# A change to a kernel

A Trainium2 kernel in raw Bass. Each change is traced through the code before it is run; then its result is given, and at the end why.

## The inputs

The reference program's inputs, by name, type and shape:

~~~text
L0_attn_x: float32 [4, 1024, 256]
L0_attn_l_q1: float32 [8]
L0_attn_l_k1: float32 [8]
L0_attn_l_q2: float32 [8]
L0_attn_l_k2: float32 [8]
L0_attn_wq: float32 [512, 256]
L0_attn_wk: float32 [512, 256]
L0_attn_wv: float32 [256, 256]
L0_attn_wo: float32 [256, 256]
L0_ffn_router_weight: float32 [8, 256]
L0_ffn_router_bias: float32 [8]
L0_ffn_gate_up_proj: float32 [8, 256, 512]
L0_ffn_gate_up_proj_bias: float32 [8, 512]
L0_ffn_down_proj: float32 [8, 256, 256]
L0_ffn_down_proj_bias: float32 [8, 256]
~~~

## The kernel

This version passes the check below. Parts that the changes do not touch are left out, as marked.

~~~python
import math
from contextlib import ExitStack
import concourse.bass as bass
from concourse import mybir
F32 = mybir.dt.float32
F32R = mybir.dt.float32r
BF16 = mybir.dt.bfloat16
U32 = mybir.dt.uint32
I32 = mybir.dt.int32
ALU = mybir.AluOpType
ACT = mybir.ActivationFunctionType
AX = mybir.AxisListType
B, S, D = 4, 1024, 256
NH, DH = 8, 32
T = B * S
E, I, LIMIT, ALPHA = 8, 256, 7.0, 1.702
# ... lines 17 to 22 stand in the diff
CT = CH // P
NCH = T // CH
QT = S // P
MASKED = -1.0e30
QKT = 2 * 2 * NH * DH // P
NIT = B * NH // 2
NQ = 2 * QT
TOP_K = 2
SLOT_TILES = T * TOP_K // P + E
KB_UNIT = 4
def credited(it, per, event):
    return (it + 1) * per + event + 1
NP = QT
# ... lines 36 to 39 left out
def long_q(p):
    return QT - 1 - p % (NP // 2)
# ... lines 42 to 75 left out
def absent(it, p):
    return isinstance(it, int) and (it == 0 and p < 0 or it == NIT - 1 and p >= NP)
def build(nc, x, wqk, wv, wo, lam, rw, rb, gu, gub, dn, dnb, out):
    with ExitStack() as ctx:
        def sb(name, shape, dt=F32, where=ctx):
            return where.enter_context(nc.sbuf_tensor(name, shape, dt))
        def sem(name):
            return ctx.enter_context(nc.semaphore(name))
        q_parts = nc.dram_tensor("q_parts", (NIT, 2, P, S), F32, kind="Internal").ap()
        k_parts = nc.dram_tensor("k_parts", (NIT, 2, P, S), F32, kind="Internal").ap()
        xn_dram = nc.dram_tensor("xn_dram", (T, D), F32, kind="Internal").ap()
        ids_dram = nc.dram_tensor("ids_dram", (SLOT_TILES * P, ID_WORDS), I32, kind="Internal").ap()
        y_dram = nc.dram_tensor("y_dram", (Y_ROWS, D), F32, kind="Internal").ap()
# ... lines 89 to 94 left out
        sum_strips = sb("sum_strips", [P, 2, 2, DH])
        VO = sb("VO", [P, NIT, QT, 2 * DH])
        d1_all = sb("d1_all", [P, B * NH, QT])
        lam_in = sb("lam_in", [P, 4, NH])
        lam_w = sb("lam_w", [P, 2, NH])
        lam_s = sb("lam_s", [P, 8])
        neg_lam = lam_s[:, 6:7]
        wo_sb = sb("wo_sb", [P, HC, D])
        weight = sb("weight", [P, T // P, TOP_K])
# ... lines 104 to 107 left out
        xs_first = sb("xs_first", [P, D])
# ... lines 109 to 117 left out
        before = routing(E * E).rearrange("p (e f) -> p e f", e=E)
# ... lines 119 to 130 left out
        def load_head(sp, it, u, Q, K):
            rows = slice(u * 2 * DH, (u + 1) * 2 * DH)
            for g in range(4):
                qp = q_parts[it, g % 2, rows, :].rearrange("(m d) t -> d m t", m=2)
                kp = k_parts[it, g // 2, rows, :].rearrange("(m d) t -> d m t", m=2)
                sp.dma_start(Q[g * DH:(g + 1) * DH, :, :].bitcast(F32), qp).then_inc(qk_loaded[u], 16)
                sp.dma_start(K[g * DH:(g + 1) * DH, :, :].bitcast(F32), kp).then_inc(qk_loaded[u], 16)
# ... lines 138 to 142 left out
        with ExitStack() as ph:
            wqk_sb = sb("wqk_sb", [P, HC, QKT * P], where=ph)
            wv_sb = sb("wv_sb", [P, HC, D + E], where=ph)
# ... lines 146 to 151 left out
            cmp = sb("cmp", [P, QT * E * E], where=ph)
            ranks = sb("ranks", [P, 3, QT, E], where=ph)
# ... lines 154 to 157 left out
            X = [sb(f"X{h}", [P, CT, D], where=ph) for h in range(2)]
            XN = [sb(f"XN{h}", [P, CT, D], where=ph) for h in range(2)]
# ... lines 160 to 203 left out
            with nc.Block(no_gpsimd_drain=True) as block:
                @block.gpsimd
                def _(pool):
# ... lines 207 to 241 left out
                    nc.gpsimd.tensor_scalar(count_128, count_f[:, 0:T // P], float(P), None, ALU.mult
                                            ).then_inc(consts_done, 1)
                @block.sync
                def _(sp):
# ... lines 246 to 249 left out
                    sp.dma_start(wv_sb[:, :, 0:D], wv.rearrange("(c p) n -> p c n", p=P)).then_inc(w_loaded, 16)
                    sp.dma_start(wv_sb[:, :, D:], rw.rearrange("(c p) n -> p c n", p=P)).then_inc(w_loaded, 16)
# ... lines 252 to 254 left out
                    xn_v = xn_dram.rearrange("(c t p) d -> c p t d", c=NCH, p=P)
# ... lines 256 to 267 left out
                    with sp.Fori(0, B - 1) as b:
# ... lines 269 to 283 left out
                def _(dve):
# ... lines 285 to 290 left out
                    def variance(b, h):
# ... lines 292 to 302 left out
                        nc.vector.tensor_scalar(ve[:], mv[:, :, 1], LN_EPS, None, ALU.add).then_inc(var_ready, 1)
                    def inverse_deviation(b, h):
# ... lines 305 to 307 left out
                        nc.vector.reciprocal(rs[:], sd[:]).then_inc(ln_step, 1)
                        dve.wait_ge(ln_step, credited(b, 2 * LN_OPS, base + 8))
                        nc.vector.tensor_tensor(nt[:], rs[:], rs[:], ALU.mult).then_inc(ln_step, 1)
                        dve.wait_ge(ln_step, credited(b, 2 * LN_OPS, base + 9))
                        nc.vector.tensor_tensor(nt[:], nt[:], ve[:], ALU.mult).then_inc(ln_step, 1)
                        dve.wait_ge(ln_step, credited(b, 2 * LN_OPS, base + 10))
                        nc.vector.tensor_scalar(nt[:], nt[:], -0.5, 1.5, ALU.mult, ALU.add).then_inc(ln_step, 1)
                        dve.wait_ge(ln_step, credited(b, 2 * LN_OPS, base + 11))
                        nc.vector.tensor_tensor(rs[:], rs[:], nt[:], ALU.mult).then_inc(ln_step, 1)
                    def normalise(b, h):
                        b, h = b + h // 2, h % 2
                        dve.wait_ge(ln_step, credited(b, 2 * LN_OPS, h * LN_OPS + 12))
                        dve.wait_ge(xn_stored[h], 16 * (b + 1))
                        dve.wait_ge(xnT_bank, credited(b, 4, 2 * h + 1 - 4))
                        for i in range(CT):
                            last = nc.vector.tensor_scalar(XN[h][:, i, :], X[h][:, i, :], mv[:, i, 0:1],
                                                           rs[:, i:i + 1], ALU.subtract, ALU.mult)
                        last.then_inc(xn_ready, 1)
# ... lines 326 to 332 left out
                    def rank(b):
# ... lines 334 to 338 left out
                        tiles = bass.ds(b * QT, QT)
                        dve.wait_ge(logits_ready, credited(b, 8, 7))
                        own = logits[:, tiles, :].unsqueeze(3).broadcast_to([P, QT, E, E])
                        other = logits[:, tiles, :].unsqueeze(2).broadcast_to([P, QT, E, E])
                        c4 = cmp[:, 0:QT * E * E].rearrange("p (t e f) -> p t e f", e=E, f=E)
                        c3 = cmp[:, 0:QT * E * E].rearrange("p (t k) -> p t k", t=QT)
                        then(nc.vector.tensor_tensor(c4, other, own, ALU.is_equal))
                        then(nc.vector.tensor_tensor(c3, c3, before.rearrange("p e f -> p (e f)").unsqueeze(1)
                                                     .broadcast_to([P, QT, E * E]), ALU.mult))
                        then(nc.vector.tensor_reduce(ranks[:, 0], c4, AX.X, ALU.add))
                        then(nc.vector.tensor_tensor(c4, other, own, ALU.is_gt))
                        then(nc.vector.tensor_reduce(ranks[:, 1], c4, AX.X, ALU.add))
                        then(nc.vector.tensor_tensor(ranks[:, 2], ranks[:, 0], ranks[:, 1], ALU.add))
# ... lines 352 to 354 left out
                        nc.vector.tensor_tensor(chosen_b[:, tiles, :], chosen[:, 0, tiles, :],
                                                chosen[:, 1, tiles, :], ALU.add).then_inc(chosen_ready, 1)
                        ck = cmp[:, 0:TOP_K * QT * E].rearrange("p (k t e) -> p k t e", k=TOP_K, e=E)
                        for k in range(TOP_K):
                            then(nc.vector.tensor_tensor(ck[:, k], chosen[:, k, tiles, :], logits[:, tiles, :],
                                                         ALU.mult))
                        then(nc.vector.tensor_reduce(top[:, 0:2, tiles], ck, AX.X, ALU.add))
                    def low_parts(b, h, tiles, then_normalise=False):
                        for i in tiles:
                            dve.wait_ge(hi_ready, credited(b, 2 * QKT, h * QKT + i))
                            scale = 1.0 / math.sqrt(DH) if i < QKT // 2 else 1.0
                            nc.vector.scalar_tensor_tensor(
                                out=PARTS[i][:, 1, :], in0=qkbank[i % 4], scalar=scale,
                                in1=PARTS[i][:, 0, :].bitcast(F32), op0=ALU.mult, op1=ALU.subtract
                            ).then_inc(lo_ready, 1)
                            if then_normalise and i in NORMALISE_AFTER:
                                (variance, inverse_deviation, normalise)[NORMALISE_AFTER.index(i)](b, h + 1)
                    def add_bias(b, h, tiles=range(CT)):
                        for i in tiles:
                            dve.wait_ge(v_ready, credited(b, 8, 4 * h + i))
                            nc.vector.tensor_tensor(logits[:, bass.ds(b * QT + h * CT + i, 1), :],
                                                    vbank[i % 2][:, D:D + E].unsqueeze(1),
                                                    rb_sb[:].unsqueeze(1), ALU.add).then_inc(logits_ready, 1)
                    variance(0, 0)
                    inverse_deviation(0, 0)
                    normalise(0, 0)
# ... lines 381 to 390 left out
                    nc.vector.tensor_tensor(lam_w[:], lam_in[:, 0:4:2, :], lam_in[:, 1:4:2, :], ALU.mult
                                            ).then_inc(lam_step, 1)
                    dve.wait_ge(lam_step, 1)
                    nc.vector.tensor_reduce(lam_s[:, 0:2], lam_w[:], AX.X, ALU.add).then_inc(lam_step, 1)
                    with dve.Fori(0, B - 1) as b:
# ... lines 396 to 417 left out
                    tokens, tiles, first, end, first_slot = (per_e[:, i] for i in range(5))
                    then(nc.vector.tensor_reduce(tokens, bank7[:, 0:NT * E].rearrange("p (t e) -> p e t", e=E), AX.X,
                                                 ALU.add))
                    low_parts(B - 1, 1, range(QKT // 2, QKT // 2 + 2))
                    ce = rcmp[:, 0:E * NT].rearrange("p (e t) -> p e t", e=E)
                    then(nc.vector.tensor_tensor(ce, tokens.unsqueeze(2).broadcast_to([P, E, NT]),
                                                 count_128.unsqueeze(1).broadcast_to([P, E, NT]), ALU.is_gt))
                    then(nc.vector.tensor_reduce(tiles, ce, AX.X, ALU.add))
                    cf = rcmp[:, 0:E * E].rearrange("p (e f) -> p e f", e=E)
                    then(nc.vector.tensor_tensor(cf, before, tiles.unsqueeze(1).broadcast_to([P, E, E]), ALU.mult))
                    then(nc.vector.tensor_reduce(first, cf, AX.X, ALU.add))
                    then(nc.vector.tensor_tensor(end, first, tiles, ALU.add))
                    nc.vector.tensor_scalar(first_slot, first, float(P), None, ALU.mult)
                    low_parts(B - 1, 1, range(QKT // 2 + 2, QKT))
                    cs = rcmp[:, 0:SLOT_TILES * E].rearrange("p (s e) -> p s e", e=E)
                    then(nc.vector.tensor_tensor(cs, end.unsqueeze(1).broadcast_to([P, SLOT_TILES, E]),
                                                 count_f.unsqueeze(2).broadcast_to([P, SLOT_TILES, E]), ALU.is_le))
                    then(nc.vector.tensor_reduce(rcmp[:, SLOT_TILES * E:], cs, AX.X, ALU.add))
# ... lines 436 to 441 left out
                    then(nc.vector.tensor_scalar(top[:, 3], top[:, 4], 1.0, None, ALU.add))
                    then(nc.vector.reciprocal(weight[:, :, 0], top[:, 3]))
                    then(nc.vector.tensor_tensor(weight[:, :, 1], weight[:, :, 0], top[:, 4], ALU.mult))
# ... lines 445 to 448 left out
                    nc.vector.tensor_scalar(neg_lam, lam_s[:, 4:5], -L_INIT, None, ALU.add
                                            ).then_inc(lam_step, 1)
                @block.scalar
                def _(act):
# ... lines 453 to 457 left out
                    def deviation(b, h):
                        b, h = b + h // 2, h % 2
                        act.wait_ge(var_ready, credited(b, 2, h))
                        nc.scalar.activation(sd[:], ve[:], ACT.Sqrt).then_inc(std_ready, 1)
# ... lines 462 to 473 left out
                    def high_parts(b, h, tiles, more=False):
                        for i in tiles:
                            act.wait_ge(qk_bank, credited(b, 2 * QKT, h * QKT + i))
                            act.wait_ge(parts_stored[i], 16 * (2 * b + h + 1))
                            scale = 1.0 / math.sqrt(DH) if i < QKT // 2 else 1.0
                            nc.scalar.mul(PARTS[i][:, 0, :], qkbank[i % 4], scale).then_inc(hi_ready, 1)
                            if i == NORMALISE_AFTER[1] and more:
                                deviation(b, h + 1)
                    def values_out(b, h, tiles=range(CT)):
                        for i in tiles:
                            act.wait_ge(v_bank, credited(b, 8, 4 * h + i))
                            nc.scalar.copy(VO[:, bass.ds(b * (NH // 2), NH // 2), h * CT + i, :],
                                           vbank[i % 2][:, 0:D].rearrange("p (j d) -> p j d", d=2 * DH)
                                           ).then_inc(v_ready, 1)
                    def chunk(b, h):
                        high_parts(b, h, range(QKT), more=True)
# ... lines 490 to 498 left out
                    with act.Fori(0, B - 1) as b:
# ... lines 500 to 509 left out
                def _(pe):
# ... lines 511 to 538 left out
                    def values(b, h, tiles=range(CT)):
                        pe.wait_ge(xnT_ready, credited(b, 4, 2 * h + 1))
                        for i in tiles:
                            pe.wait_ge(logits_ready, credited(b, 8, 4 * h + i - 2))
                            for c in range(HC):
                                last = nc.tensor.matmul(vbank[i % 2][:, 0:D + E],
# ... lines 545 to 554 left out
                    with pe.Fori(0, B - 1) as b:
# ... lines 556 to 567 left out
        dn_sb = sb("dn_sb", [P, HC, E, D])
        dnb_sb = sb("dnb_sb", [P, E, D])
        with ExitStack() as ph:
            Qs = [Qs_first, sb("Qs_second", [P, 2, S], F32R, where=ph)]
            Ks = [Ks_first, sb("Ks_second", [P, 2, S], F32R, where=ph)]
            Vj = [sb(f"Vj{u}", [P, QT, DH], where=ph) for u in range(2)]
# ... lines 574 to 576 left out
            Ob = [sb(f"Ob{i}", [P, P + 2 * DH], where=ph) for i in range(2)]
            dsum = [sb(f"dsum{u}", [P, QT, 2], where=ph) for u in range(2)]
            nmax = sb("nmax", [P, 2 * NQ], where=ph)
            sort_slot = sb("sort_slot", [P, NP // 2, TOP_K], U32, where=ph)
            sort_id = xs_first[:, D - NP * ID_WORDS:].bitcast(I32).rearrange(
# ... lines 582 to 585 left out
            d1_kept = sem("d1_kept")
# ... lines 587 to 598 left out
            short_exped = sem("short_exped")
# ... lines 600 to 622 left out
            def run_pairs(eng, ahead, frame):
                for p in range(-ahead, NP):
                    frame(0, p)
                with eng.Fori(1, NIT - 1) as it:
                    for p in range(NP):
                        frame(it, p)
                for p in range(NP):
                    frame(NIT - 1, p)
            with nc.Block(no_gpsimd_drain=True) as block:
                @block.sync
                def _(sp):
# ... lines 634 to 640 left out
                    def load_expert(e):
                        one = bass.ds(e, 1)
# ... lines 643 to 647 left out
                    with sp.Fori(0, FREE_EXPERTS) as it:
# ... lines 649 to 652 left out
                    with sp.Fori(FREE_EXPERTS, E) as it:
# ... lines 654 to 656 left out
                    with sp.Fori(E, SORT_ITS + 2) as it:
# ... lines 658 to 663 left out
                    with sp.Fori(SORT_ITS + 2, NIT - 1) as it:
# ... lines 665 to 667 left out
                def _(pool):
                    pool.sem_inc(vj_ready, 2)
                    pool.sem_inc(d1_kept, 2)
                    def copy_v(it, u):
                        pool.wait_ge(pv_done, credited(it, NP, NP // 2 * (u + 1) - 1 - NP))
                        nc.gpsimd.tensor_copy(Vj[u][:].unsqueeze(1), VO[:, bass.ds(it, 1), :, u * DH:(u + 1) * DH]
                                              ).then_inc(vj_ready, 1)
                    def keep_rows(it, p):
# ... lines 676 to 682 left out
                        nc.gpsimd.tensor_copy(
                            VO[:, bass.ds(of, 1), lo:hi + 1:hi - lo, h * DH:(h + 1) * DH],
# ... lines 685 to 695 left out
                    def double(src, span):
                        nc.gpsimd.tensor_copy(run[1 - src][:, 0:span, :], run[src][:, 0:span, :])
                        then(nc.gpsimd.tensor_tensor(run[1 - src][:, span:, :], run[src][:, span:, :],
                                                     run[src][:, 0:NT - span, :], ALU.add))
                    def slots_of_tokens():
                        then(nc.gpsimd.tensor_tensor(run[0][:], run[1][:], pre, ALU.add))
                        then(nc.gpsimd.tensor_tensor(run[1][:], run[0][:],
                                                     first_slot.unsqueeze(1).broadcast_to([P, NT, E]), ALU.add))
                    def slots_chosen():
                        for k in range(TOP_K):
                            then(nc.gpsimd.tensor_tensor(ck[:, k], chosen[:, k], run[1][:], ALU.mult))
                    def slots_kept():
                        cv = rcmp[:, 0:TOP_K * NT * E].rearrange("p (v e) -> p v e", e=E)
                        then(nc.gpsimd.tensor_tensor(cv[:, :, 0:4], cv[:, :, 0:4], cv[:, :, 4:8], ALU.add))
                        then(nc.gpsimd.tensor_tensor(cv[:, :, 0:2], cv[:, :, 0:2], cv[:, :, 2:4], ALU.add))
                        then(nc.gpsimd.tensor_tensor(cv[:, :, 0:1], cv[:, :, 0:1], cv[:, :, 1:2], ALU.add))
# ... lines 712 to 728 left out
                    def sort_ids(it, p):
                        if p == 0:
                            if not isinstance(it, int):
                                pool.wait_ge(ids_sorted, 16 * NP * (it - 1))
                            tiles = bass.ds((it - 1) * (NP // 2), NP // 2)
                            nc.gpsimd.tensor_copy(sort_slot[:], slot_of[:, tiles, :]).then_inc(row_slot_ready, 1)
                            nc.gpsimd.tensor_copy(sort_id, row_ids[:, tiles, :].unsqueeze(3).broadcast_to(
# ... lines 736 to 739 left out
                        for n in SORT_AT.get(p, ()):
                            i, k = n // TOP_K, n % TOP_K
                            pool.indirect_dma_start(ids_dram, bass.IndirectOffsetOnAxis(sort_slot[:, i, k:k + 1], 0),
                                                    sort_id[:, i, k, :], None).then_inc(ids_sorted, 16)
                    def tokens_of_slots():
                        pool.wait_ge(rows_known, 16)
                        for i, (row, token) in enumerate(((slot_rows, slot_tokens), (slot_tokens, slot_tokens))):
                            past = xs_first[:, 0:SLOT_TILES].bitcast(I32)
                            nc.gpsimd.tensor_scalar(past, row[:], T, T, ALU.is_ge, ALU.mult).then_inc(tokens_step, 1)
# ... lines 749 to 751 left out
                    def keep_d1(it, u):
# ... lines 753 to 755 left out
                        nc.gpsimd.tensor_copy(d1_all[:, bass.ds(it * 2 + u, 1), :],
                                              dsum[u][:, :, 0].unsqueeze(1)).then_inc(d1_kept, 1)
                    def iteration(it, after):
                        for p in range(NP):
# ... lines 760 to 765 left out
                            after(it, p)
# ... lines 767 to 769 left out
                    def first_rows(it, p):
                        if p == 1:
                            tokens_of_slots()
                            pool.indirect_dma_start(xs_first[:], None, xn_dram, bass.IndirectOffsetOnAxis(
# ... lines 774 to 777 left out
                    with pool.Fori(2, SORT_ITS + 1) as it:
                        iteration(it, sort_ids)
                    with pool.Fori(SORT_ITS + 1, NIT - 1) as it:
                        iteration(it, nothing)
                    iteration(NIT - 1, first_rows)
                    keep_rows(NIT - 1, NP)
# ... lines 784 to 824 left out
                def sum_rows(p):
                    return nc.tensor.matmul(ob[:, P:P + 2 * DH], Ob[p % 2][:, 0:P],
                                            sum_strips[:, layout(p), :, :].rearrange("p m d -> p (m d)"),
                                            start=True, stop=True, skip_group_check=True)
                def values(it, p):
# ... lines 830 to 839 left out
                    for first, final, g, k, i, kb in strips(p):
                        last = nc.tensor.matmul(
                            ob[DH * g:DH * (g + 1), 0:P], Vj[head][:, kb, :],
                            AT[unit(p, k) % 6][:, i * P:(i + 1) * P], start=first, stop=final,
                            tile_position=(0, DH * g), skip_group_check=True)
                    last.then_inc(pv_done, 1)
                @block.tensor
                def _(pe):
# ... lines 848 to 861 left out
                    pe.wait_ge(o_out, credited(NIT - 1, NP, NP - 1))
                    sum_rows(NP - 1).then_inc(pv_done, 1)
                def exp_long(it, p, m):
# ... lines 865 to 870 left out
                    if m == 0:
                        nc.scalar.wait_ge(turned, credited(it, UNITS, unit(p - LONG_PR, LONG1)))
                        if p % (NP // 2) == 0:
                            nc.scalar.wait_ge(d1_kept, credited(it, 2, head - 2))
                    nc.scalar.activation(long_probs(p)[:, m, 0:N], long_slot[m][:, 0:N], ACT.Exp,
                                         bias=nmax[:, 4 * p + m:4 * p + m + 1], scale=1.0,
                                         accum_out=dsum[head][:, q, m:m + 1]).then_inc(long_exped, 1)
                def exp_short(it, p, m):
# ... lines 879 to 886 left out
                    nc.scalar.activation(short_probs(p)[:, m, 0:N], short_at(p, m)[:, 0:N], ACT.Exp,
                                         bias=nmax[:, 4 * p + 2 + m:4 * p + 3 + m], scale=1.0,
# ... lines 889 to 898 left out
                def out_rows(it, p):
# ... lines 900 to 904 left out
                    nc.scalar.copy(Ob[p % 2][:], ob[:, 0:P + 2 * DH]).then_inc(o_out, 1)
                @block.scalar
                def _(act):
# ... lines 908 to 921 left out
                    act.wait_ge(pv_done, credited(NIT - 1, NP, NP))
                    act.wait_ge(o_kept, credited(NIT - 1, NP, NP - 2))
                    nc.scalar.copy(Ob[0][:, P:], ob[:, P:P + 2 * DH]).then_inc(o_out, 1)
# ... lines 925 to 948 left out
                def inverse(it, p):
# ... lines 950 to 954 left out
                    nc.vector.reciprocal(rec[:, 2 * p:2 * p + 2], both(dsum[head_of(p)][:, :, 1], p)
                                         ).then_inc(rec_done, 1)
                def ratio(it, p):
# ... lines 958 to 961 left out
                    nc.vector.scalar_tensor_tensor(out=coef[:, 2 * p:2 * p + 2],
                                                   in0=both(dsum[head_of(p)][:, :, 0], p), scalar=neg_lam,
                                                   in1=rec[:, 2 * p:2 * p + 2], op0=ALU.mult, op1=ALU.mult
                                                   ).then_inc(coef_done, 1)
                def combine_long(it, p):
# ... lines 967 to 972 left out
                    nc.vector.scalar_tensor_tensor(
                        out=probs[:, 0, 0:N], in0=probs[:, 1, 0:N], scalar=coef[:, 2 * p + 1:2 * p + 2],
                        in1=probs[:, 0, 0:N], op0=ALU.mult, op1=ALU.add).then_inc(long_combined, 1)
                def combine_short(it, p):
# ... lines 977 to 982 left out
                    nc.vector.scalar_tensor_tensor(
                        out=probs[:, 0, 0:N], in0=probs[:, 1, 0:N], scalar=coef[:, 2 * p:2 * p + 1],
                        in1=probs[:, 0, 0:N], op0=ALU.mult, op1=ALU.add).then_inc(short_combined, 1)
                @block.vector
                def _(dve):
# ... lines 988 to 990 left out
                    dve.sem_inc(coef_done, NP)
                    dve.sem_inc(long_combined, NP)
                    dve.sem_inc(short_combined, NP)
                    def frame(it, p):
                        max_short(it, p + 1, 1)
                        max_long(it, p + 2, 0)
                        inverse(it, p + 1)
                        combine_short(it, p)
                        ratio(it, p + 1)
                        max_short(it, p + 2, 0)
# ... lines 1001 to 1006 stand in the diff
            hid = [sb(f"hid{u}", [P, 2 * I], where=ph) for u in range(2)]
            gate_tanh = [sb(f"gate_tanh{u}", [P, I], where=ph) for u in range(2)]
            glu = [sb(f"glu{u}", [P, I], where=ph) for u in range(2)]
            up = [sb(f"up{u}", [P, I], where=ph) for u in range(2)]
            act_in = [sb(f"act_in{u}", [P, I], where=ph) for u in range(2)]
            act_T = [sb(f"act_T{u}", [P, HC, P], where=ph) for u in range(2)]
            ys = [sb(f"ys{u}", [P, D], where=ph) for u in range(2)]
            xs_turned = sem("xs_turned")
            xsT_ready = sem("xsT_ready")
            hid_bank = sem("hid_bank")
# ... lines 1017 to 1034 left out
            with nc.Block(no_gpsimd_drain=True) as block:
                @block.gpsimd
                def _(pool):
                    def rows_in(n):
                        pool.wait_ge(xs_turned, seen(n // 2 - 1, n % 2))
                        pool.indirect_dma_start(xs[n % 2][:], None, xn_dram, bass.IndirectOffsetOnAxis(
                            slot_tokens[:, n:n + 1], 0)).then_inc(xs_loaded[n % 2], 16)
                    def results_out(n):
                        pool.wait_ge(y_ready, seen(n // 2, n % 2))
                        pool.indirect_dma_start(y_dram, bass.IndirectOffsetOnAxis(slot_rows[:, n:n + 1], 0),
                                                ys[n % 2][:], None).then_inc(y_stored[n % 2], 16)
                    pool.indirect_dma_start(xs[1][:], None, xn_dram, bass.IndirectOffsetOnAxis(
                        slot_tokens[:, 1:2], 0)).then_inc(xs_loaded[1], 16)
                    for u in range(2):
# ... lines 1049 to 1058 stand in the diff
                    registers = [eng.alloc_register(f"expert{n}") for n in range(4)]
                    def load(i):
                        eng.load(registers, expert_rows[0:1, bass.ds(i, 1), :].rearrange("p o n -> p (o n)"))
                        return [bass.RuntimeValue.of_register_unchecked(r, min_val=0, max_val=E - 1)
                                for r in registers]
                    return load
                def there(it, n):
                    return not isinstance(it, int) or 0 <= 2 * it + n < SLOT_TILES
                def run_steps(eng, step, load=None):
                    load = load or (lambda it: None)
                    step(0, 0, load(0))
                    with eng.Fori(0, NIT3 - 2) as it:
# ... lines 1071 to 1086 left out
                def gate_and_up(it, n, experts_of):
# ... lines 1088 to 1093 left out
                    for c in range(HC):
                        last = nc.tensor.matmul(hbank[u], xsT[u][:, c, :],
                                                gu_sb[:, c, bass.ds(e, 1), :].rearrange("p o n -> p (o n)"),
# ... lines 1097 to 1108 left out
                def down(it, n, experts_of):
# ... lines 1110 to 1115 left out
                    for c in range(HC):
                        last = nc.tensor.matmul(ybank[u][:, 0:D], act_T[u][:, c, :],
                                                dn_sb[:, c, bass.ds(e, 1), :].rearrange("p o n -> p (o n)"),
# ... lines 1119 to 1143 left out
                def gate_curve(it, n):
# ... lines 1145 to 1149 left out
                    nc.scalar.activation(gate_tanh[u][:], hid[u][:, 0:I], ACT.Tanh, scale=ALPHA / 2
# ... lines 1151 to 1171 left out
                def hidden(it, n, experts_of):
# ... lines 1173 to 1177 left out
                    nc.vector.tensor_tensor(hid[u][:], hbank[u],
                                            gub_sb[:, bass.ds(e, 1), :].rearrange("p o n -> p (o n)"), ALU.add
# ... lines 1180 to 1187 left out
                def activate(it, n):
# ... lines 1189 to 1192 left out
                    nc.vector.scalar_tensor_tensor(out=glu[u][:], in0=gate_tanh[u][:], scalar=1.0,
                                                   in1=hid[u][:, 0:I], op0=ALU.add, op1=ALU.mult
# ... lines 1195 to 1200 left out
                    nc.vector.scalar_tensor_tensor(out=act_in[u][:], in0=up[u][:], scalar=1.0, in1=glu[u][:],
                                                   op0=ALU.add, op1=ALU.mult).then_inc(act_ready, 1)
                def output(it, n, experts_of):
# ... lines 1204 to 1209 left out
                    nc.vector.scalar_tensor_tensor(out=ys[u][:], in0=ybank[u][:, 0:D], scalar=0.5,
                                                   in1=dnb_sb[:, bass.ds(e, 1), :].rearrange("p o n -> p (o n)"),
                                                   op0=ALU.mult, op1=ALU.add).then_inc(y_ready, 1)
# ... lines 1213 to 1216 left out
                    load = expert_loader(dve)
                    hidden(0, 0, load(0))
                    gate(0, 0)
                    def step(it, n, e):
                        activate(it, n)
                        hidden(it, n + 1, e)
                        gate(it, n + 1)
                        output(it, n - 1, e)
                    run_steps(dve, step, load)
        with ExitStack() as ph:
# ... lines 1227 to 1234 stand in the diff
            On = sb("On", [P, CT, D], where=ph)
            OnT = sb("OnT", [P, CT, HC, P], where=ph)
            ff = [sb(f"ff{h}", [P, CT, D], where=ph) for h in range(2)]
            ft = [sb(f"ft{h}", [P, CT, D], where=ph) for h in range(2)]
            xr_loaded = [sem(f"xr_loaded{h}") for h in range(2)]
# ... lines 1240 to 1250 stand in the diff
            att_bank = sem("att_bank")
            ff_half = sem("ff_half")
            ff_ready = sem("ff_ready")
            ft_ready = sem("ft_ready")
            silu_ready = sem("silu_ready")
            gated = sem("gated")
            res_ready = sem("res_ready")
            stored = [sem(f"stored{h}") for h in range(2)]
# ... lines 1259 to 1265 stand in the diff
                    x_v = x.rearrange("(b h t p) d -> b h p t d", b=B, h=2, p=P)
                    out_v = out.rearrange("(b h t p) d -> b h p t d", b=B, h=2, p=P)
                    y_v = y_dram[0:TOP_K * T, :].rearrange("(k b h t p) d -> k b h p t d", k=TOP_K, b=B, h=2, p=P)
                    def load_y(b, h):
                        for k in range(TOP_K):
                            sp.dma_start(yg[h][:, :, k, :], y_v[k, b, h]).then_inc(y_loaded[h], 16)
                    def load_x(b, h):
                        sp.dma_start(xr[h][:], x_v[b, h]).then_inc(xr_loaded[h], 16)
                    def store(b, h):
                        sp.wait_ge(res_ready, credited(b, 2, h))
# ... lines 1276 to 1279 left out
                    with sp.Fori(0, B - 1) as b:
                        for h in range(2):
                            sp.wait_ge(ff_ready, credited(b, 2, h))
                            load_y(b + 1, h)
                            store(b, h)
                            sp.wait_ge(stored[h], 16 * (b + 1))
                            load_x(b + 1, h)
                    for h in range(2):
                        store(B - 1, h)
                    for h in range(2):
# ... lines 1290 to 1314 stand in the diff
                        pe.sem_inc(s, 4)
                    def project(b, h):
                        pe.wait_ge(on_ready, credited(b, 4, 2 * h + 1))
                        for k in range(2):
                            pe.wait_ge(onT_ready, credited(b, 4, 2 * h + k - 2))
                            for t in range(HT):
                                for c in range(HC):
                                    n = t * HC + c
                                    last = nc.tensor.transpose(tbank[k][:, n * P:(n + 1) * P],
                                                               On[:, k * HT + t, c * P:(c + 1) * P], ident[:])
                            last.then_inc(on_turned, 1)
                        pe.wait_ge(gated, credited(b, 2, h - 1))
                        for k in range(2):
                            pe.wait_ge(onT_ready, credited(b, 4, 2 * h + k))
                            for t in range(HT):
                                for c in range(HC):
                                    last = nc.tensor.matmul(wbank[k][:, t * D:(t + 1) * D],
                                                            OnT[:, k * HT + t, c, :], wo_sb[:, c, :],
                                                            start=(c == 0), stop=(c == HC - 1))
                            last.then_inc(att_bank, 1)
                    with pe.Fori(0, B) as b:
                        for h in range(2):
                            project(b, h)
# ... lines 1338 to 1348 stand in the diff
                        act.wait_ge(picked, credited(b, 2, h))
                        for i in range(CT):
# ... lines 1351 to 1361 stand in the diff
                    def turned_out(b, h):
                        act.wait_ge(att_bank, credited(b, 4, 2 * h - 1))
                        for k in range(2):
                            act.wait_ge(on_turned, credited(b, 4, 2 * h + k))
# ... lines 1366 to 1409 stand in the diff
                            last = nc.vector.scalar_tensor_tensor(
# ... lines 1411 to 1419 stand in the diff
                                to = On[:, :, j * 2 * DH:(j + 1) * 2 * DH].rearrange(
                                    "p t (a c) -> p t a c", c=GROUP)
                                o4 = VO[:, bass.ds(b * (NH // 2) + j, 1), h * CT:(h + 1) * CT, :].rearrange(
                                    "p o t (a c) -> p (o t) a c", c=GROUP)
                                r4 = root[:, j, :].rearrange("p (t a) -> p t a", t=CT).unsqueeze(3).broadcast_to(
                                    [P, CT, 2 * DH // GROUP, GROUP])
                                last = nc.vector.tensor_tensor(to, o4, r4, ALU.mult)
                            last.then_inc(on_ready, 1)
                    def finish(b, h):
                        dve.wait_ge(ft_ready, credited(b, 2, h))
                        nc.vector.scalar_tensor_tensor(out=ft[h][:], in0=ft[h][:], scalar=1.0, in1=ff[h][:],
                                                       op0=ALU.add, op1=ALU.mult).then_inc(silu_ready, 1)
                        dve.wait_ge(silu_ready, credited(b, 2, h))
                        for k in range(2):
                            dve.wait_ge(att_bank, credited(b, 4, 2 * h + k))
                            part = ft[h][:, k * HT:(k + 1) * HT, :].rearrange("p t d -> p (t d)")
                            last = nc.vector.tensor_tensor(part, part, wbank[k][:], ALU.mult)
                        last.then_inc(gated, 1)
# ... lines 1438 to 1444 stand in the diff
    import numpy as np
    import concourse.bacc as bacc
    from concourse.bass_utils import run_bass_kernel_spmd
    def heads(w):
        return np.asarray(w).reshape(2, NH, DH, D).transpose(3, 1, 0, 2).reshape(D, 2 * NH * DH)
    arrays = {
        "x": np.asarray(L0_attn_x).reshape(T, D),
        "wqk": np.concatenate([heads(L0_attn_wq), heads(L0_attn_wk)], axis=1),
        "wv": np.asarray(L0_attn_wv).T,
        "wo": np.asarray(L0_attn_wo).T,
# ... lines 1455 to 1457 left out
        "gu": np.asarray(L0_ffn_gate_up_proj).reshape(E, D, I, 2).transpose(1, 0, 3, 2).reshape(D, E, 2 * I),
# ... lines 1459 to 1466 left out
    out = nc.dram_tensor("out", (T, D), F32, kind="ExternalOutput").ap()
    build(nc, *args, out)
    r = run_bass_kernel_spmd(nc, [arrays], core_ids=[0])
    return r.results[0]["out"].reshape(B, S, D)
~~~

## The check

Each version is built for the chip and then run in the instruction-level simulator with its race detector on. The run must end, and the outputs must be finite and agree with the reference within bounds. A version can fail by a data race, a semaphore race, a deadlock, NaN or inf, wrong values, a read of memory that it has not written, or a refusal by the build. The simulator fills memory that was never written with NaN and refuses most reads of bytes that still belong to an earlier tile.

## Change 1, to the kernel above

~~~diff
--- before.py
+++ after.py
@@ -17,6 +17,7 @@
 L_INIT = 0.8 - 0.6 * math.exp(-0.3 * 1)
 LN_EPS, RMS_EPS = 1e-5, 1e-6
 GROUP = DH // NH
+HALF_GAIN = math.sqrt(GROUP) * (1.0 - L_INIT) / 2
 P = 128
 HC = D // P
 CH = 512
@@ -1001,6 +1002,8 @@
                         max_long(it, p + 2, 1)
                         combine_long(it, p + 1)
                     run_pairs(dve, 2, frame)
+        eps_all = sb("eps_all", [P, NCH, CT * NH])
+        eps_step = sem("eps_step")
         with ExitStack() as ph:
             xs = [xs_first, sb("xs_second", [P, D], where=ph)]
             xsT = [sb(f"xsT{u}", [P, HC, P], where=ph) for u in range(2)]
@@ -1049,10 +1052,23 @@
                         pool.dma_start(ys[u][:], xn_dram[0:P, :]).then_inc(y_stored[u], 16)
                     for n in range(2, AHEAD):
                         rows_in(n)
+                    def eps_terms(c):
+                        d1 = d1_all[:, c // 2 * NH:(c // 2 + 1) * NH, c % 2 * CT:(c % 2 + 1) * CT].rearrange(
+                            "p (j u) t -> p j u t", u=2)
+                        nc.gpsimd.tensor_tensor(eps_all[:, c, :].rearrange("p (j t u) -> p j u t", t=CT, u=2),
+                                                d1, d1, ALU.mult).then_inc(eps_step, 1)
+                        if c == NCH - 1:
+                            pool.wait_ge(eps_step, NCH)
+                            nc.gpsimd.tensor_scalar(eps_all[:], eps_all[:], GROUP * RMS_EPS / HALF_GAIN ** 2, None, ALU.mult
+                                                    ).then_inc(eps_step, 1)
                     for n in range(SLOT_TILES):
                         if n + AHEAD < SLOT_TILES:
                             rows_in(n + AHEAD)
                         results_out(n)
+                        if n == 0:
+                            pool.wait_ge(d1_kept, credited(NIT - 1, 2, 1))
+                        if n < NCH:
+                            eps_terms(n)
                     for u in range(2):
                         pool.wait_ge(y_stored[u], 16 * (NIT3 + 1))
                 def expert_loader(eng):
@@ -1227,8 +1243,7 @@
             xr = [sb(f"xr{h}", [P, CT, D], where=ph) for h in range(2)]
             yg = [sb(f"yg{h}", [P, CT, TOP_K, D], where=ph) for h in range(2)]
             yw = [sb(f"yw{h}", [P, CT, TOP_K], where=ph) for h in range(2)]
-            d1x = sb("d1x", [P, NH, CT], where=ph)
-            d1e = sb("d1e", [P, NH // 2, CT, 2], where=ph)
+            minus_half = sb("minus_half", [P, 1], where=ph)
             sq = sb("sq", [P, NH // 2, CT * 2 * DH], where=ph)
             square_sum = sb("square_sum", [P, NH // 2, CT * 2 * DH // GROUP], where=ph)
             root = sb("root", [P, NH // 2, CT * 2 * DH // GROUP], where=ph)
@@ -1240,11 +1255,9 @@
             picked = sem("picked")
             y_loaded = [sem(f"y_loaded{h}") for h in range(2)]
             sq_ready = sem("sq_ready")
-            d1_step = sem("d1_step")
             summed = sem("summed")
             ms_ready = sem("ms_ready")
             root_ready = sem("root_ready")
-            recip_ready = sem("recip_ready")
             on_ready = sem("on_ready")
             on_turned = sem("on_turned")
             onT_ready = sem("onT_ready")
@@ -1259,7 +1272,6 @@
             tbank = [bank[2][:, 0:CH], bank[2][:, CH:]]
             wbank = [bank6, bank7]
             HT = CT // 2
-            half_gain = math.sqrt(GROUP) * (1.0 - L_INIT) / 2
             with nc.Block(no_gpsimd_drain=True) as block:
                 @block.sync
                 def _(sp):
@@ -1290,25 +1302,37 @@
                         sp.wait_ge(stored[h], 16 * B)
                 @block.gpsimd
                 def _(pool):
-                    pool.sem_inc(picked, 2)
-                    with pool.Fori(0, B) as b:
+                    for s in (picked, ms_ready, root_ready):
+                        pool.sem_inc(s, 2)
+                    def pick(b, h):
+                        pool.wait_ge(ff_ready, credited(b, 2, h - 2))
+                        c = b * QT + h * CT
+                        nc.gpsimd.tensor_copy(yw[h][:], weight[:, bass.ds(c, CT), :]).then_inc(picked, 1)
+                    def inverse_root(b, h):
+                        pool.wait_ge(summed, credited(b, 2, h))
+                        per_head = square_sum[:].rearrange("p j (n a) -> p (j n) a", a=DH // GROUP)
+                        nc.gpsimd.tensor_tensor(
+                            per_head, per_head, eps_all[:, bass.ds(2 * b + h, 1), :].rearrange("p o n -> p (o n)")
+                            .unsqueeze(2).broadcast_to([P, CT * NH, DH // GROUP]), ALU.add).then_inc(ms_ready, 1)
+                        pool.wait_ge(ms_ready, credited(b, 2, h))
+                        pool.wait_ge(on_ready, credited(b, 4, 2 * h - 1))
+                        nc.gpsimd.tensor_tensor(root[:].rearrange("p j a -> p (j a)"),
+                                                square_sum[:].rearrange("p j a -> p (j a)"),
+                                                minus_half[:].broadcast_to([P, CT * D // GROUP]), ALU.pow
+                                                ).then_inc(root_ready, 1)
+                    nc.gpsimd.memset(minus_half[:], -0.5).then_inc(eps_step, 1)
+                    pool.wait_ge(eps_step, NCH + 2)
+                    for h in range(2):
+                        pick(0, h)
+                    inverse_root(0, 0)
+                    with pool.Fori(0, B - 1) as b:
                         for h in range(2):
-                            pool.wait_ge(ff_ready, credited(b, 2, h - 2))
-                            c = b * QT + h * CT
-                            nc.gpsimd.tensor_copy(yw[h][:], weight[:, bass.ds(c, CT), :]).then_inc(picked, 1)
+                            inverse_root(b + (h + 1) // 2, (h + 1) % 2)
+                            pick(b + 1, h)
+                    inverse_root(B - 1, 1)
                 def outputs(b, h):
                     return VO[:, bass.ds(b * (NH // 2), NH // 2), h * CT:(h + 1) * CT, :].rearrange(
                         "p j t d -> p j (t d)")
-                def run_chunks(eng, first, second):
-                    def batch(b, more):
-                        for h in range(2):
-                            if more or h == 0:
-                                first(b + (h + 1) // 2, (h + 1) % 2)
-                            second(b, h)
-                    first(0, 0)
-                    with eng.Fori(0, B - 1) as b:
-                        batch(b, True)
-                    batch(B - 1, False)
                 @block.tensor
                 def _(pe):
                     for s in (on_turned, att_bank):
@@ -1338,11 +1362,11 @@
                 @block.scalar
                 def _(act):
                     act.sem_inc(onT_ready, 4)
-                    for s in (sq_ready, ff_half, root_ready, ft_ready):
+                    for s in (sq_ready, ff_half, ft_ready):
                         act.sem_inc(s, 2)
                     def squares(b, h):
-                        act.wait_ge(ms_ready, credited(b, 2, h - 1))
-                        nc.scalar.activation(sq[:], outputs(b, h), ACT.Square).then_inc(sq_ready, 1)
+                        act.wait_ge(summed, credited(b, 2, h - 1))
+                        nc.scalar.activation(sq[:], outputs(b, h), ACT.Square, scale=1.0 / HALF_GAIN).then_inc(sq_ready, 1)
                     def first_expert(b, h):
                         act.wait_ge(res_ready, credited(b, 2, h - 2))
                         act.wait_ge(y_loaded[h], 16 * TOP_K * (b + 1))
@@ -1351,11 +1375,7 @@
                             last = nc.scalar.activation(ff[h][:, i, :], yg[h][:, i, 0, :], ACT.Copy,
                                                         scale=yw[h][:, i, 0:1])
                         last.then_inc(ff_half, 1)
-                    def curves(b, h):
-                        act.wait_ge(on_ready, credited(b, 4, 2 * h - 1))
-                        act.wait_ge(ms_ready, credited(b, 2, h))
-                        nc.scalar.activation(root[:], square_sum[:], ACT.Sqrt, scale=1.0 / half_gain ** 2
-                                             ).then_inc(root_ready, 1)
+                    def silu_curve(b, h):
                         act.wait_ge(res_ready, credited(b, 2, h - 2))
                         act.wait_ge(ff_ready, credited(b, 2, h))
                         nc.scalar.activation(ft[h][:], ff[h][:], ACT.Tanh, scale=0.5).then_inc(ft_ready, 1)
@@ -1366,44 +1386,30 @@
                             nc.scalar.copy(OnT[:, k * HT:(k + 1) * HT, :, :].rearrange("p t c n -> p (t c n)"),
                                            tbank[k]).then_inc(onT_ready, 1)
                     squares(0, 0)
-                    first_expert(0, 0)
-                    curves(0, 0)
+                    turned_out(0, 0)
                     def batch(b, more):
                         for h in range(2):
                             after = (b + (h + 1) // 2, (h + 1) % 2)
                             if more or h == 0:
                                 squares(*after)
-                            turned_out(b, h)
+                            first_expert(b, h)
+                            silu_curve(b, h)
                             if more or h == 0:
-                                first_expert(*after)
-                                curves(*after)
+                                turned_out(*after)
                     with act.Fori(0, B - 1) as b:
                         batch(b, True)
                     batch(B - 1, False)
                 @block.vector
                 def _(dve):
-                    for s in (on_ready, d1_step):
-                        dve.sem_inc(s, 4)
-                    for s in (summed, ms_ready, recip_ready, ff_ready, silu_ready, gated, res_ready):
+                    dve.sem_inc(on_ready, 4)
+                    for s in (summed, ff_ready, silu_ready, gated, res_ready):
                         dve.sem_inc(s, 2)
-                    def normalise(b, h):
-                        nc.vector.tensor_copy(d1x[:], d1_all[:, bass.ds(b * NH, NH), h * CT:(h + 1) * CT]
-                                              ).then_inc(d1_step, 1)
-                        dve.wait_ge(d1_step, credited(b, 4, 2 * h))
-                        d1p = d1x[:].rearrange("p (j u) t -> p j u t", u=2)
-                        nc.vector.tensor_tensor(d1e[:].rearrange("p j t u -> p j u t"), d1p, d1p, ALU.mult
-                                                ).then_inc(d1_step, 1)
+                    def group_sums(b, h):
                         dve.wait_ge(sq_ready, credited(b, 2, h))
                         dve.wait_ge(root_ready, credited(b, 2, h - 1))
                         nc.vector.tensor_reduce(square_sum[:], sq[:].rearrange("p j (a c) -> p j a c", c=GROUP), AX.X,
                                                 ALU.add).then_inc(summed, 1)
-                        dve.wait_ge(d1_step, credited(b, 4, 2 * h + 1))
-                        dve.wait_ge(summed, credited(b, 2, h))
-                        per_head = square_sum[:].rearrange("p j (n a) -> p (j n) a", a=DH // GROUP)
-                        nc.vector.scalar_tensor_tensor(
-                            out=per_head, in0=d1e[:].rearrange("p j t u -> p (j t u)").unsqueeze(2)
-                            .broadcast_to([P, CT * NH, DH // GROUP]), scalar=GROUP * RMS_EPS, in1=per_head,
-                            op0=ALU.mult, op1=ALU.add).then_inc(ms_ready, 1)
+                    def both_experts(b, h):
                         dve.wait_ge(ff_half, credited(b, 2, h))
                         dve.wait_ge(y_loaded[h], 16 * TOP_K * (b + 1))
                         for i in range(CT):
@@ -1411,9 +1417,8 @@
                                 out=ff[h][:, i, :], in0=yg[h][:, i, 1, :], scalar=yw[h][:, i, 1:2],
                                 in1=ff[h][:, i, :], op0=ALU.mult, op1=ALU.add)
                         last.then_inc(ff_ready, 1)
+                    def scaled_rows(b, h):
                         dve.wait_ge(root_ready, credited(b, 2, h))
-                        nc.vector.reciprocal(root[:], root[:]).then_inc(recip_ready, 1)
-                        dve.wait_ge(recip_ready, credited(b, 2, h))
                         dve.wait_ge(on_turned, credited(b, 4, 2 * h - 1))
                         for k in range(2):
                             for j in range(2 * k, 2 * k + 2):
@@ -1438,7 +1443,20 @@
                         dve.wait_ge(gated, credited(b, 2, h))
                         dve.wait_ge(xr_loaded[h], 16 * (b + 1))
                         nc.vector.tensor_tensor(xr[h][:], ft[h][:], xr[h][:], ALU.add).then_inc(res_ready, 1)
-                    run_chunks(dve, normalise, finish)
+                    def batch(b, more):
+                        for h in range(2):
+                            after = (b + (h + 1) // 2, (h + 1) % 2)
+                            if more or h == 0:
+                                group_sums(*after)
+                            both_experts(b, h)
+                            if more or h == 0:
+                                scaled_rows(*after)
+                            finish(b, h)
+                    group_sums(0, 0)
+                    scaled_rows(0, 0)
+                    with dve.Fori(0, B - 1) as b:
+                        batch(b, True)
+                    batch(B - 1, False)
 def kernel(L0_attn_x, L0_attn_l_q1, L0_attn_l_k1, L0_attn_l_q2, L0_attn_l_k2, L0_attn_wq, L0_attn_wk, L0_attn_wv,
            L0_attn_wo, L0_ffn_router_weight, L0_ffn_router_bias, L0_ffn_gate_up_proj, L0_ffn_gate_up_proj_bias,
            L0_ffn_down_proj, L0_ffn_down_proj_bias):
~~~

### Trace

1. The hunks in order.
 - `HALF_GAIN` becomes a module constant after `GROUP`.
 - `eps_all` [P, 8, 32] and `eps_step` are made between the second and third phases.
 - The third phase's Pool loop gains `eps_terms` and a wait on `d1_kept`.
 - `d1x` and `d1e` go; `minus_half` [P, 1] comes.
 - `d1_step`, `recip_ready` and the local `half_gain` go.
 - Pool now owns `ms_ready` and `root_ready`, through `pick` and `inverse_root`; `run_chunks` goes.
 - ACT: `squares` waits on `summed` and scales; `curves` loses its Sqrt; the order of calls changes.
 - DVE: `normalise` splits into `group_sums`, `both_experts` and `scaled_rows`; the reciprocal goes; a new `batch` sets the order.

2. Constants. GROUP = 32 // 8 = 4, and L_INIT stands above. HALF_GAIN = 2 * (1 - 0.3555) / 2, about 0.644, equal to the deleted expression. CT = 4, NCH = 8, QT = 8, NIT = 16, SLOT_TILES = 64 + 8 = 72.

3. `eps_all` costs 8 * 32 * 4 = 1024 bytes and outlives the third phase. It is made through `ctx` after the second `ph` closes, so it may lie on bytes that phase used; the phases are separate Blocks, and its writer is Pool in the next Block. `d1x` and `d1e` were 128 bytes each, and `minus_half` takes at most about that. Growth is small.

4. Is `d1_all` complete when Pool reads it? `pool.sem_inc(d1_kept, 2)` plus one increment per `keep_d1`, 16 iterations by 2, gives 34. The wait is `credited(NIT - 1, 2, 1)` = 16*2 + 2 = 34, the very last. The calls of `keep_d1` are left out, but `d1_all` has 32 head rows, each written by one such call carrying one increment, and the old phase read all of them. So 34 is reached. Since Pool writes and then reads, the Trainium skill's warning about consecutive Pool instructions across Q7 cores is also answered by this wait.

5. Shapes of `eps_terms`. For c = 0: rows 0:8, tiles 0:4, [P, 8, 4] viewed as [P, 4, 2, 4]. For c = 5: rows 16:24, tiles 4:8. For c = 7: rows 24:32, tiles 4:8. The output `"p (j t u) -> p j u t"` is also [P, 4, 2, 4]. The stored order j, t, u equals that of the deleted `d1e`. All operands are fp32 in SBUF, which GpSimd may touch. `n < NCH` reaches 0..7 since 72 > 8, so every slot is written.

6. `eps_step`. Eight products, then `wait_ge(eps_step, NCH)`, then the in-place scale makes 9; the memset makes 10; `wait_ge(eps_step, NCH + 2)` asks for 10. Each threshold needs every earlier increment, so no other increment can meet it early. `minus_half` is written under its own name before the pow reads it.

7. Can the added wait in the expert loop hang? All its increments come from the second phase on the same engine, already issued. It closes.

8. Arithmetic. Old: 1 / sqrt((sum + GROUP*RMS_EPS*d1²) / HG²). New: the squares of VO/HG are summed, GROUP*RMS_EPS/HG² * d1² is added, and the power -0.5 is taken. These are identical apart from rounding. `square_sum` is [P, 4, 64]; with a = 8 it becomes [P, 32, 8]; `eps_all` at 2*b + h gives [P, 32], broadcast to [P, 32, 8]. The (j, t, u) order matches on both sides.

9. Is `ALU.pow` legal in a GpSimd `tensor_tensor`? Its operands are three SBUF tensors of [P, 256] (CT*D//GROUP = 256, and 4*64 = 256), the third a step-0 broadcast. The Trainium skill does not say whether Pool has pow. The printed lines show no conflict; this stays a residual risk. Its base is positive whenever d1 or a square is nonzero.

10. Hazards on `square_sum`. DVE writes it in `group_sums` after `root_ready` credited(b, 2, h-1): 2 for (0,0), which is the credit, 3 for (0,1), which is Pool's pow of (0,0). Pool adds after `summed` and raises to the power after `ms_ready`. The last reader is therefore done before the next overwrite.

11. Hazards on `root`. Pool writes it after `on_ready` credited(b, 4, 2*h-1): 4 at (0,0), 6 at (0,1). `scaled_rows(0,0)` adds two to the credit of 4, giving 6 when its k = 1 products have finished. For (3,1): 16+1+1 = 18 = 4 + 7*2. DVE reads after `root_ready`. With the reciprocal removed, no second writer remains.

12. `sq`: ACT rewrites it after `summed` credited(b, 2, h-1), and the only reader is the reduce that carries that increment. Moving from `ms_ready` to `summed` loses nothing, since ACT no longer reads `square_sum`.

13. Who gives the credits? Pool gives `picked`, `ms_ready` and `root_ready` 2 each; ACT drops `root_ready`; DVE drops `ms_ready` but keeps `summed`, `ff_ready`, `silu_ready`, `gated`, `res_ready`. Each is credited once, by the engine that increments it.

14. `pick`. Before the loop (0,0) and (0,1) wait for 1 and 2, within the credit. `pick(1,0)` waits for `ff_ready` 3, meaning `both_experts(0,0)` is done; that function waited on `ff_half`, so ACT's read of `yw[0]` is done too. b + 1 runs 1..3, so all eight picks occur. `inverse_root` goes (0,0), (0,1), (1,0) ... (3,0), then (3,1).

15. Does the new order lock up? Start: squares(0,0), group_sums(0,0), inverse_root(0,0), scaled_rows(0,0), PE transposes (0,0), turned_out(0,0) with `att_bank` credit 4. Next ACT does squares(0,1), first_expert(0,0), silu_curve(0,0); DVE does group_sums(0,1), both_experts(0,0). Pool's inverse_root(0,1) lets scaled_rows(0,1) run. PE projects (0,0), so turned_out(0,1) sees `att_bank` 6. PE's project(0,1) then waits `gated` 3 from finish(0,0), which needs `ft_ready` (0,0) and `att_bank` (0,0). No cycle.

16. A middle trip, h = 1, b = 0: squares(1,0) needs `summed` (0,1); scaled_rows(1,0) needs `on_turned` (0,1) and precedes finish(0,1). project(0,1) needs turned_out(0,1), issued earlier on ACT, and `gated` (0,0). turned_out(1,0) needs `att_bank` (0,1), which does not need finish(0,1). Pool's pick(1,1) after inverse_root(1,0) waits for both_experts(0,1), which stands before scaled_rows(1,0). The trip closes.

17. The tail: batch(3, False) does h = 0 with after (3,1), then only both_experts(3,1) and finish(3,1); ACT matches with first_expert and silu_curve. `wbank` of (3,1) is written after `gated` (3,0). Counts agree on both sides.

18. Weighing: no race, missing credit, unwritten read or cycle was found. The riskiest new access is Pool's overwrite of the single `root` while DVE may still multiply by it; `pool.wait_ge(on_ready, credited(b, 4, 2 * h - 1))` closes it. The pow operand remains the main doubt. The forecast is a pass.

Verdict before the run: it passes the check (chance of passing: 83 in 100).

### Result

The version passed the check.

## Why change 1 passed

A near version failed with a data race:

~~~text
RaceCondition: Single-core race (core 0)
READ(d1_all) without proper synchronization with prior op WRITE(d1_all) which is Pool instruction #325, but this READ is only synchronized with Pool instructions through #323.
Prior Instruction I-2484 :  PL TensorCopy wait:S[short_exped]>=272 out=[dt.float32@d1_all_set+248:[[256, 128], [1, 8]]] in=[dt.float32@dsum1_set:[[16, 128], [2, 8]]]  update:S[d1_kept]++1
Current Instruction I-4842 :  PL TensorTensor out=[dt.float32@eps_all_set+192:[[256, 128], [8, 4], [1, 2], [2, 4]]] in=[dt.float32@d1_all_set+192:[[256, 128], [8, 8], [1, 4]], dt.float32@d1_all_set+192:[[256, 128], [8, 8], [1, 4]]] op=AluOpType.mult  update:S[eps_step]++1
~~~

From that version to this one:

~~~diff
--- before.py
+++ after.py
@@ -1066,4 +1066,6 @@
                             rows_in(n + AHEAD)
                         results_out(n)
+                        if n == 0:
+                            pool.wait_ge(d1_kept, credited(NIT - 1, 2, 1))
                         if n < NCH:
                             eps_terms(n)
~~~

The easiest place to break is the move of the `d1_all` read onto Pool. `keep_d1` writes `d1_all` with a Pool `tensor_copy` that does `.then_inc(d1_kept, 1)`; `eps_terms` then reads it with a Pool `tensor_tensor`. The race detector does not count program order on one engine as covering this. The Trainium skill's GPSIMD page asks for a wait on the producer's semaphore where a Pool instruction reads partitions that a different Q7 core wrote; here both instructions start at partition 0 and cover all 128, so that page alone does not decide the case.

The line that keeps it right is `pool.wait_ge(d1_kept, credited(NIT - 1, 2, 1))`, run at `n == 0`. It asks for 16 * 2 + 2 = 34: the credit of 2 plus all 32 copies. Without it the message names the pair. I-2484 writes eight floats at offset 248, row 31, the last head. I-4842 reads from offset 192, rows 24 to 31, tiles 0 to 3, which is c = 6. Pool was synchronized only through #323, and the write is #325.

The deciding rule comes from the message: the check wants a semaphore wait before this Pool read of what Pool wrote. The other moved hand-overs (`summed`, `ms_ready`, `on_ready`, `root_ready`) each carry their own wait.

The trace in hindsight. The forecast was right. Step 4 decided it: it found the wait, counted 34 correctly and named the Pool-to-Pool hazard that the near version's message shows. Steps 10, 11 and 15 recount correctly, such as `on_ready` 4, then 6, then 18.



Step 18 ranks the overwrite of `root` as riskiest; the near version shows the `d1_all` read was at least as exposed, and step 4 had closed it.

Steps 4 and 7 rest partly on left-out calls of `keep_d1`; the pass supports the count of 34. The doubt of step 9 about `ALU.pow` on Pool is settled for the build and simulator only; on a chip it is not run.

To carry over. When a change moves a read onto the Pool engine that also wrote the data, check for a wait on the writer's semaphore that reaches the last write's count; the check does not take the shared queue as ordering the two.
